# A change to a kernel

A Trainium2 kernel in raw Bass. Each change is traced through the code before it is run; then its result is given, and at the end why.

## The inputs

From the reference program:

~~~python
kernel_name = 'mk_lm_tower_d1_tok_ids512_r4_312ec1'
~~~

The reference program's inputs, by name, type and shape:

~~~text
x: int32 [128, 128]
L0_tok_pos_table: float32 [512, 128]
L0_tok_nest_table: float32 [16, 128]
L0_tok_seg_table: float32 [8, 128]
L0_tok_W: float32 [384, 128]
L0_attn_wq: float32 [128, 8, 64]
L0_attn_bq: float32 [8, 64]
L0_attn_wk: float32 [128, 8, 64]
L0_attn_bk: float32 [8, 64]
L0_attn_wv: float32 [128, 8, 64]
L0_attn_bv: float32 [8, 64]
L0_attn_wo: float32 [8, 64, 128]
L0_attn_bo: float32 [128]
L0_ffn_router_w: float32 [8, 128]
L0_ffn_router_b: float32 [8]
L0_ffn_fc1_w: float32 [8, 512, 128]
L0_ffn_fc1_b: float32 [8, 512]
L0_ffn_fc2_w: float32 [8, 128, 256]
L0_ffn_fc2_b: float32 [8, 128]
~~~

## The kernel

This version passes the check below. Parts that the changes do not touch are left out, as marked.

~~~python
import numpy as np
import concourse.bass as bass
from concourse import mybir
from concourse.alu_op_type import AluOpType as ALU
from contextlib import ExitStack
S = 128
D = 128
HEADS, HD = 8, 64
PAIRS = HEADS // 2
NEST, SEG = 16, 8
PARTS = 3
CODES = PARTS * (NEST + SEG)
EXPERTS, HID = 8, 256
D2 = D + EXPERTS
FC1 = 2 * HID
GB = 4
OB = 2 * GB
BLK = 256
PART = D + 2
ROW = 2 * PART
TOKEN, BASE, TARGET = D + 1, PART, ROW - 1
WEIGHT = (ROW - 2, D)
GOES_TO = (TARGET, TOKEN)
W1ROW = 2 * FC1
TOPK = 2
HQ = S // 2
PACK = 2 * S + 2 * HQ
LISTS = TOPK * EXPERTS
XBUFS = 8
WBUFS = 4
MASKED = -1.0e38
EPS = 1e-5
LEAD = 64
SW_LEAD = 16
PER_SEQUENCE = ("project", "probsT0", "probsT1", "mix", "scale1")
def octet_steps(octets_done):
    steps = []
    def late(*step):
        if step[1] + octets_done * (OB if step[0] in PER_SEQUENCE else 2) >= 0:
            steps.append(step)
    for k in range(OB):
        half, n = k // GB, k % GB
# ... lines 43 to 80 left out
            late("route_logits", half - 1)
            late("route_top", half - 1)
            late("route_weight", half - 2)
        late("scatter", half - 3, 2 * n, 2 * n + 2)
        if n == 1:
            steps.append(("residual", half + 1))
        if octets_done == 0:
# ... lines 88 to 92 left out
                steps.append(("b2_parts", k))
    return steps
FINAL = (
    ((("route_rows", -3), ("route_apply", -2), ("route_find", -2), ("route_choose", -2)), (("scatter", -3, 0, 4),)),
    ((("route_ranks", -2), ("route_fill", -2), ("route_weight", -2)), (("scatter", -3, 4, 8),)),
    ((("route_rows", -2), ("route_norm", -1)), (("route_rstd", -1), ("scatter", -2, 0, 4))),
    ((("route_scale", -1), ("route_top", -1), ("route_find", -1)), (("residual", 1), ("scatter", -2, 4, 8))),
    ((("route_choose", -1), ("route_ranks", -1), ("route_fill", -1), ("route_weight", -1)), ()),
    ((("route_rows", -1), ("route_norm", 0)), (("route_rstd", 0), ("scatter", -1, 0, 4))),
    ((("route_scale", 0), ("route_top", 0), ("route_find", 0), ("route_choose", 0)), (("scatter", -1, 4, 8),)),
    ((("route_ranks", 0), ("route_fill", 0), ("route_weight", 0)), ()),
)
def final_steps():
    steps = []
    for k in range(OB):
        if k < GB:
            steps += [("key", 1, k), ("query", 1, k)]
        if k == 0:
            steps.append(("mix", -2))
        steps += [("scores", k), ("scale1", k - 1), ("max", k), ("probsT0", k - 1), ("probsT1", k - 1)]
        if k < GB:
            steps.append(("value", 1, k))
        steps += [("project", k - 2), ("exp", k, 0), ("exp", k, 1), ("mix", k - 1)]
        steps += [*FINAL[k][0], ("scale0", k), *FINAL[k][1]]
    steps += [("scale1", OB - 1), ("route_rows", 0), ("scatter", 0, 0, 4)]
    steps += [("probsT0", OB - 1), ("probsT1", OB - 1), ("project", OB - 2), ("mix", OB - 1), ("project", OB - 1)]
    steps += [(w, 1) for w in ("route_norm", "route_rstd", "route_logits", "route_top", "route_find", "route_choose", "route_ranks", "route_fill",
                               "route_apply", "route_weight", "route_rows")]
    return steps + [("scatter", 1, 0, 4), ("scatter", 0, 4, 8), ("scatter", 1, 4, 8)]
def first_steps():
    steps = [(w, 0) for w in ("onehot", "split", "embed", "embed_add", "embed_r", "vtable", "stats", "rstd")] + [("onehot", 1)]
    steps += [("norm", 0), ("normT", 0), ("embed", 1), ("embed_add", 1), ("embed_r", 1), ("xlo", 0), ("bias", 0)]
    behind = ((("stats", 1), ("rstd", 1)), (("norm", 1), ("normT", 1)), (("xlo", 1),), (("residual", 0),))
    for n in range(PAIRS):
        steps += [(w, 0, n) for w in ("key", "query")] + [*behind[n]]
    return steps + [("vsplit", 0)]
def build(nc, a, out, codes_dram, xs, spare, nseq):
    F32, F32R, BF16, I32 = mybir.dt.float32, mybir.dt.float32r, mybir.dt.bfloat16, mybir.dt.int32
    ACT = mybir.ActivationFunctionType
    AX = mybir.AxisListType.X
    groups = nseq // GB
    octets = nseq // OB
    U32 = mybir.dt.uint32
    NT = nseq * S
    PH = NT // BLK + EXPERTS
    R = NT + BLK
    PR = EXPERTS * (R + BLK)
    TRASH = LISTS + EXPERTS
    ctx = ExitStack()
    with ctx:
        def sb(name, shape, dt=F32):
            return ctx.enter_context(nc.sbuf_tensor(name, shape, dt))
        def sem(name):
            return ctx.enter_context(nc.semaphore(name))
        led = []
        def led_sem(name):
            s = sem(name)
            led.append(s)
            return s
# ... lines 152 to 181 left out
        def scratch(room, parts, cols, dt=F32):
            at = taken[room]
            n = cols // 2 if dt == BF16 else cols
            taken[room] += n
            t = v[room][0:parts].rearrange("p a b -> p (a b)")[:, at:at + n]
            return t if dt == F32 else t.bitcast(dt)
# ... lines 188 to 197 left out
        masked = [sb(f"masked{i}", [S, HEADS, S]) for i in range(2)]
# ... lines 199 to 201 left out
        probs = [sb(f"probs{i}", [S, HEADS, S]) for i in range(2)]
# ... lines 203 to 209 left out
        residual = [sb(f"residual{i}", [S, GB, D2]) for i in range(2)]
# ... lines 211 to 217 left out
        normed2 = [sb(f"normed2_{i}", [S, GB, ROW]) for i in range(2)]
# ... lines 219 to 221 left out
        gap = sb("gap", [S, GB]); gap_exp = sb("gap_exp", [S, GB]); gap_one = sb("gap_one", [S, GB])
        ranks = sb("ranks", [S, 2, TOPK, GB, EXPERTS]); filled = sb("filled", [S, GB + 1, TOPK, EXPERTS])
        rows_f = sb("rows_f", [S, TOPK, GB, EXPERTS]); rows_2 = sb("rows_2", [S, TOPK, GB, EXPERTS]); row_f = sb("row_f", [S, TOPK, GB])
        row = [sb(f"row{i}", [S, TOPK, GB], I32) for i in range(2)]
        ends = sb("ends", [1, LISTS], I32)
        block_no = sb("block_no", [1, PH]); tiles_f = sb("tiles_f", [1, TOPK, EXPERTS]); tiles_i = sb("tiles_i", [1, TOPK, EXPERTS], I32)
        tiles_end = sb("tiles_end", [1, EXPERTS]); passed = masked[0][0:1].rearrange("p a b -> p (a b)")[:, 0:PH * EXPERTS].rearrange("p (t e) -> p t e", e=EXPERTS)
# ... lines 229 to 243 left out
        pad_rows = sb("pad_rows", [S, 2, 2, ROW])
        xt = [t[:].rearrange("p a b -> p (a b)")[:, m * 2 * ROW:(m + 1) * 2 * ROW].rearrange("p (r c) -> p r c", r=2)
              for t in (*v, kT[0]) for m in range(GB * HEADS * HD // (2 * ROW))][0:XBUFS]
        y = [t[:].rearrange("p a b -> p (a b)")[:, m * ROW:(m + 1) * ROW].rearrange("p (r c) -> p r c", r=2)
             for t in (*probs, masked[0]) for m in range(HEADS * S // ROW)][0:XBUFS]
        x3_hi = [xT_hi[0][:, 0:BLK], xT_hi[1][:, 0:BLK]]; x3_lo = [xT_lo[0][:, 0:BLK], xT_lo[1][:, 0:BLK]]
        gate = [masked[1][:, 4 * i:4 * i + 4].rearrange("p (a b) s -> p a (b s)", a=2) for i in range(2)]
        actT = [probsT[:, 4 * i:4 * i + 4].rearrange("p (a b) s -> p a (b s)", a=2) for i in range(2)]
        ps = ctx.enter_context(nc.psum_tensor("ps", [128, 8, 512], F32))
        SCORES, PROBST, MIX, QUERY, KEY, VALUE = 0, 2, 4, 5, 6, 7
# ... lines 254 to 279 left out
        ranks_full = led_sem("ranks_full"); ranks_ready = led_sem("ranks_ready")
        filled_step = led_sem("filled_step"); rows_a = led_sem("rows_a"); rows_b = led_sem("rows_b"); rows_c = led_sem("rows_c")
        row_ready = led_sem("row_ready"); filled_next = led_sem("filled_next"); token_ready = led_sem("token_ready")
        scattered = [[sem(f"scattered{par}_{k}") for k in range(TOPK)] for par in range(2)]
        filled_start = led_sem("filled_start"); ends_ready = led_sem("ends_ready")
        table_own = led_sem("table_own"); table_ready = led_sem("table_ready"); numbers_ready = led_sem("numbers_ready"); experts_ready = led_sem("experts_ready"); low_ready = led_sem("low_ready"); high_ready = led_sem("high_ready")
        xt_in = [led_sem(f"xt_in{i}") for i in range(XBUFS)]
        base_in = [led_sem(f"base_in{i}") for i in range(XBUFS)]
        x3T_full = led_sem("x3T_full"); x3hi_ready = led_sem("x3hi_ready"); x3lo_ready = led_sem("x3lo_ready")
        h1_full = led_sem("h1_full"); h2_full = led_sem("h2_full"); gate_ready = led_sem("gate_ready"); actT_ready = led_sem("actT_ready")
        fc2_full = led_sem("fc2_full"); y_ready = led_sem("y_ready")
        added = [sem(f"added{i}") for i in range(XBUFS)]
        silu_in = led_sem("silu_in")
        s_w1 = sem("s_w1"); s_w2 = sem("s_w2"); s_b1 = sem("s_b1"); s_w1hi = sem("s_w1hi"); s_w1lo = sem("s_w1lo"); s_wrT = sem("s_wrT"); s_psz = sem("s_psz"); tab_full = sem("tab_full"); tab_copied = sem("tab_copied"); s_vtable = sem("s_vtable"); s_masks = sem("s_masks"); rstd_put = led_sem("rstd_put"); s_b2 = sem("s_b2")
        s_zero = sem("s_zero"); wait_carried = sem("wait_carried"); s_trash = sem("s_trash")
        block = ctx.enter_context(nc.Block())
        xs_parts = xs[1].rearrange("n (a c) -> (n a) c", a=2)
        def bank_of(kind, G, opening):
            if not opening:
                return VALUE
            return {"embed": (SCORES, PROBST), "embed_r": (SCORES + 1, PROBST + 1), "normT": (VALUE, MIX)}[kind][G]
        def carry_wait(eng):
            eng.sem_inc(wait_carried, 1)
        XB, H1, H2, YB = [0, 7], [1, 3], [2, 4], [5, 6]
        @block.sync
        def _(sp):
# ... lines 306 to 326 left out
            def load_codes(G, par):
                sp.wait_ge(onehot_ready, LEAD + G - 1)
                sp.dma_start(code_rows[par][0:PARTS * NEST], codes_dram[0:1, bass.ds(G * GB * S, GB * S)].broadcast_to([PARTS * NEST, GB * S])).then_inc(codes_in[par], 16)
                sp.dma_start(code_rows[par][PARTS * NEST:CODES], codes_dram[1:2, bass.ds(G * GB * S, GB * S)].broadcast_to([PARTS * SEG, GB * S])).then_inc(codes_in[par], 16)
# ... lines 331 to 344 left out
            def octet(o, steps):
                for st in steps:
# ... lines 347 to 352 left out
                    if st[0] == "route_norm":
                        G = 2 * o + st[1]
                        sp.wait_ge(h2_ready, LEAD + GB * (G + 1))
                        for k in range(TOPK):
                            sp.wait_ge(scattered[st[1] % 2][k], SW_LEAD + 16 * GB * (o + (st[1] - st[1] % 2) // 2))
                            carry_wait(sp)
                        sp.dma_start(normed2[st[1] % 2][:, :, BASE:BASE + D], h2[st[1] % 2][:, :, 0:D]).then_inc(h2_stored[st[1] % 2], 16)
            def first_rows(i):
                return nc.values_load_multi_w_load_instructions(table[0:1, bass.ds(XBUFS * i, XBUFS)], engines=[mybir.EngineType.SP], min_val=0,
                                                                max_val=PR - BLK, skip_runtime_bounds_check_because="make_table keeps each block inside its list")[1]
            def load_rows(k, i, j, first):
                sp.wait_ge(added[j], SW_LEAD + 32 * i)
                carry_wait(sp)
                sp.dma_start(xt[j], xs[k][bass.ds(first, BLK)].rearrange("(p r) c -> p r c", r=2)).then_inc(xt_in[j], 16)
            def load_part(i, j, part, first):
                if part == 0:
                    sp.wait_ge(added[j], SW_LEAD + 32 * i)
                    carry_wait(sp)
                cols = slice(part * PART, (part + 1) * PART)
                rows = xs[1][bass.ds(first, BLK)].rearrange("(p r) c -> p r c", r=2)
                sp.dma_start(xt[j][:, :, cols], rows[:, :, cols]).then_inc((xt_in, base_in)[part][j], 16)
            load_codes(0, 0)
            load_codes(1, 1)
            sp.dma_start(cd[nseq:nseq + 2 * OB], codes_sb[0:2 * OB]).then_inc(s_codes_more, 16)
# ... lines 377 to 389 left out
            def turn(k, i):
                first = first_rows(i)
                for j in range(XBUFS):
                    load_rows(k, i, j, first[j])
            sp.wait_ge(s_trash, 16 * 16)
            sp.wait_ge(table_ready, LEAD + 1)
            for par in range(2):
                sp.wait_ge(scattered[par][0], SW_LEAD + 16 * GB * octets)
            turn(0, 0)
            with sp.Fori(1, turns) as i:
                turn(0, i)
            for par in range(2):
                sp.wait_ge(scattered[par][1], SW_LEAD + 16 * GB * octets)
            sp.wait_ge(table_ready, LEAD + 2)
            first = first_rows(turns)
            for j in range(XBUFS):
                load_part(turns, j, 0, first[j])
            for j in range(XBUFS):
                sp.wait_ge(added[j], SW_LEAD + 32 * turns)
            for j in range(XBUFS):
                load_part(turns, j, 1, first[j])
            with sp.Fori(turns + 1, TOPK * turns) as i:
                turn(1, i)
            for j in range(XBUFS):
                sp.wait_ge(added[j], SW_LEAD + 32 * (TOPK * PH // XBUFS))
        @block.gpsimd
        def _(pool):
            own = [0]
            def link(ins):
                own[0] += 1
                ins.then_inc(p_own, 1)
                pool.wait_ge(p_own, own[0])
# ... lines 422 to 467 left out
            def step(o, st, opening=False):
                kind, i = st[0], st[1]
                if kind == "rstd":
                    G = 2 * o + i
# ... lines 472 to 477 left out
                elif kind == "route_rstd":
                    G = 2 * o + i
# ... lines 480 to 484 left out
                    pool.tensor_tensor(rstd2[:], var_eps2[:], minus_half[:], ALU.pow).then_inc(rstd2_ready, 1)
                elif kind in ("route_scale", "route_apply"):
                    G = 2 * o + i
                    for k in range(TOPK):
                        pool.wait_ge(scattered[i % 2][k], SW_LEAD + 16 * GB * (o + (i - i % 2) // 2))
                    pool.wait_ge(token_ready, LEAD + G)
                    carry_wait(pool)
                    pool.tensor_scalar(normed2[i % 2][:, :, TOKEN:TOKEN + 1].bitcast(I32), normed2[1 - i % 2][:, :, TOKEN:TOKEN + 1].bitcast(I32),
                                       float(GB * S), None, ALU.add).then_inc(token_ready, 1)
                elif kind == "pad":
                    if i > 0:
                        pool.wait_ge(s_pads_out, i)
                    place = i * 2 * BLK
                    link(pool.iota(pad_rows[:, :, :, TARGET:ROW].bitcast(I32), pattern=[[2 * BLK, 2], [2, 2], [0, 1]],
                                   base=2 * (PR + place) + 1, channel_multiplier=4))
                    pool.iota(pad_rows[:, :, :, TOKEN:TOKEN + 1].bitcast(I32), pattern=[[BLK, 2], [1, 2], [0, 1]], base=NT + place,
                              channel_multiplier=2).then_inc(s_pads, 1)
                elif kind == "scale0":
# ... lines 503 to 521 left out
                elif kind == "residual":
                    G = 2 * o + i
# ... lines 524 to 543 left out
                elif kind == "route_fill":
                    G = 2 * o + i
# ... lines 546 to 557 left out
                elif kind == "scatter":
# ... lines 559 to 562 left out
                    pool.wait_ge(normed2_ready, LEAD + G + 1)
                    pool.wait_ge(h2_stored[par], LEAD + 16 * (o + (i - par) // 2 + 1))
                    carry_wait(pool)
                    for k, j in [divmod(n, GB) for n in range(st[2], st[3])]:
                        pool.indirect_dma_start((xs[0], xs_parts)[k], bass.IndirectOffsetOnAxis(ap=row[par][:, k, j:j + 1].bitcast(U32), axis=0),
                                                normed2[par][:, j, 0:(ROW, PART)[k]], None).then_inc(scattered[par][k], 16)
            pool.wait_ge(s_zero, 1)
            for n, s in enumerate([*scattered[0], *scattered[1], *added]):
                pool.dma_start(spare[n:n + 1], zeros[0:1]).then_inc(s, SW_LEAD)
            pool.wait_ge(s_pool, 1)
            pool.tensor_copy(filled[:, 0], region[:]).then_inc(filled_start, 1)
# ... lines 574 to 593 left out
            for k in range(TOPK):
                with pool.Fori(k * (PH // XBUFS), (k + 1) * (PH // XBUFS)) as i:
                    for j in range(XBUFS):
                        pool.wait_ge(y_ready, LEAD + XBUFS * i + j + 1)
                        carry_wait(pool)
                        for r in range(2):
                            pool.indirect_dma_start((xs_parts, out)[k],
                                                    bass.IndirectOffsetOnAxis(ap=xt[j][:, r, GOES_TO[k]:GOES_TO[k] + 1].bitcast(U32), axis=0),
                                                    y[j][:, r, 0:(PART, D)[k]], None).then_inc(added[j], 16)
        @block.scalar
        def _(act):
            for s in led[0::2]:
# ... lines 606 to 624 left out
            def halve(n, z):
                act.wait_ge(x3T_full, LEAD + n + 1)
                act.wait_ge(h2_full, LEAD + n - 1)
                nc.scalar.copy(x3_hi[z], ps[:, XB[z], 0:BLK]).then_inc(x3hi_ready, 1)
            def weights(n, j, e):
                act.wait_ge(actT_ready, LEAD + 2 * (n - WBUFS + 1))
                carry_wait(act)
                nc.scalar.copy(b1_now[j % WBUFS][:], b1_all[:, bass.ds(e * 4, 4)])
                nc.scalar.copy(w1_now[j % WBUFS][:, FC1:W1ROW], w1_parts[:, bass.ds(e, 1), FC1:W1ROW].bitcast(F32).rearrange("p a c -> p (a c)")).then_inc(low_ready, 1)
            def block_of(n, j, experts, last=False, ahead=True):
                z = j % 2
                act.wait_ge(h1_full, LEAD + n + 1)
                act.wait_ge(actT_ready, LEAD + 2 * (n - 1))
                for f in range(2):
                    nc.scalar.activation(gate[z][:, f], ps[:, H1[z], f * BLK:(f + 1) * BLK], ACT.Silu,
                                         bias=b1_now[j % WBUFS][:, f:f + 1]).then_inc(gate_ready, 1)
                if ahead:
                    weights(n + WBUFS - 1, (j + WBUFS - 1) % XBUFS, (experts >> (3 * j)) & (EXPERTS - 1))
                if not last:
                    halve(n + 2, z)
            def step(o, st, opening=False):
# ... lines 646 to 694 left out
                elif kind == "route_ranks":
                    G = 2 * o + i
# ... lines 697 to 725 left out
            act.wait_ge(experts_ready, LEAD + 1)
            def experts_of(i):
                return act.value_load(table_p[0:1, bass.ds(i, 1)], min_val=0, max_val=EXPERTS ** XBUFS - 1)
            for n in range(2):
                halve(n, n)
            for k in range(TOPK):
                with act.Fori(k * PH // XBUFS, (k + 1) * PH // XBUFS - 1) as i:
                    experts = experts_of(i)
                    for j in range(XBUFS):
                        block_of(XBUFS * i + j, j, experts)
                if k == 0:
                    act.wait_ge(experts_ready, LEAD + TOPK)
                experts = experts_of((k + 1) * PH // XBUFS - 1)
                for j in range(XBUFS):
                    block_of((k + 1) * PH - XBUFS + j, j, experts, last=(k == TOPK - 1 and j >= XBUFS - 2), ahead=(k < TOPK - 1 or j < XBUFS - WBUFS + 1))
        @block.vector
        def _(dve):
            own = [0]
            def link(ins):
                own[0] += 1
                ins.then_inc(s_dve, 1)
                dve.wait_ge(s_dve, own[0])
            V = nc.vector
# ... lines 749 to 799 left out
            def invert(par, e):
                V.reciprocal(inv_sums[par][:, e, 0:4].rearrange("p (a r) -> p a r", a=2), sums[par][:, e, 0:2].unsqueeze(2).broadcast_to([S, 2, 2]))
                return V.reciprocal(inv_sums[par][:, e, 4:6], sums[par][:, e, 2:4])
            def step(o, st, opening=False, final=False):
# ... lines 804 to 941 left out
                elif kind == "route_rows":
                    dve.wait_ge(rows_a, LEAD + G + 1)
                    dve.wait_ge(row_ready, LEAD + G)
                    V.tensor_reduce(row_f[:], rows_2[:], AX, ALU.add).then_inc(rows_b, 1)
                    dve.wait_ge(rows_b, LEAD + G + 1)
                    for k in range(TOPK):
                        dve.wait_ge(scattered[par][k], SW_LEAD + 16 * GB * (o + (i - par) // 2))
                    V.tensor_copy(row[par][:, 0], row_f[:, 0])
                    V.tensor_scalar(row[par][:, 1], row_f[:, 1], 2.0, None, ALU.mult)
                    V.tensor_scalar(normed2[par][:, :, TARGET:ROW].bitcast(I32), row_f[:, 1].unsqueeze(2), 2.0, 1.0,
                                    ALU.mult, ALU.add).then_inc(row_ready, 1)
            def raw_logits(G, par):
                dve.wait_ge(rstd2_ready, LEAD + G + 1)
                V.tensor_tensor(raw[:], h2[par][:, :, D:D2], rstd2[:].unsqueeze(2).broadcast_to([S, GB, EXPERTS]), ALU.mult).then_inc(raw_ready, 1)
            def apply_norm(o, i, par):
                for k in range(TOPK):
                    dve.wait_ge(scattered[par][k], SW_LEAD + 16 * GB * (o + (i - par) // 2))
                for j in range(GB):
                    ins = V.tensor_scalar(normed2[par][:, j, 0:D], h2[par][:, j, 0:D], moments2[:, j, 0:1], rstd2[:, j:j + 1],
                                          ALU.subtract, ALU.mult)
                ins.then_inc(normed2_ready, 1)
            def add_bias(G):
                dve.wait_ge(raw_ready, LEAD + G + 1)
                dve.wait_ge(top_at_ready, LEAD + G)
                V.tensor_tensor(logits[:], raw[:],
                                bias_r[:].unsqueeze(1).broadcast_to([S, GB, EXPERTS]), ALU.add).then_inc(logits_ready, 1)
            def group_turn(o, i):
                return o + (0 if i >= 0 else -1)
            table_steps = [0]
            def link_table(ins):
                table_steps[0] += 1
                ins.then_inc(table_own, 1)
                dve.wait_ge(table_own, LEAD + table_steps[0])
            def count_blocks():
                dve.wait_ge(ends_ready, LEAD + 1)
                link_table(V.tensor_copy(ends_f[:, :, 0:EXPERTS], ends[:].rearrange("p (k e) -> p k e", k=TOPK)))
                link_table(V.tensor_tensor(tiles_f[:], ends_f[:, :, 0:EXPERTS], region[0:1], ALU.subtract))
                link_table(V.tensor_scalar(tiles_i[:], tiles_f[:], float(BLK - 1), None, ALU.add))
                link_table(V.tensor_scalar(tiles_i[:], tiles_i[:], 8, None, ALU.logical_shift_right))
                link_table(V.tensor_copy(tiles_9[:, :, 0:EXPERTS], tiles_i[:]))
                link_table(V.scalar_tensor_tensor(origin[:], tiles_9[:], float(-BLK), ends_f[:], ALU.mult, ALU.add))
                link_table(V.tensor_tensor(apart[:], origin[:, :, 1:EXPERTS + 1], ends_f[:, :, 0:EXPERTS], ALU.subtract))
# ... lines 984 to 999 left out
            def rest(n, z):
                dve.wait_ge(x3hi_ready, LEAD + n + 1)
                V.tensor_tensor(x3_lo[z], ps[:, XB[z], 0:BLK], x3_hi[z].bitcast(F32), ALU.subtract).then_inc(x3lo_ready, 1)
            def give(k, i, j, apart=False):
                dve.wait_ge(fc2_full, LEAD + XBUFS * i + j + 1)
                dve.wait_ge(added[j], SW_LEAD + 32 * i)
                if apart:
                    dve.wait_ge(base_in[j], LEAD + 16)
                for r in range(2):
                    ins = V.scalar_tensor_tensor(y[j][:, r, 0:D], ps[:, YB[j % 2], r * D:(r + 1) * D], xt[j][:, r, WEIGHT[k]:WEIGHT[k] + 1],
                                                 xt[j][:, r, BASE:BASE + D], ALU.mult, ALU.add)
                ins.then_inc(y_ready, 1)
            def block_of(n, j):
                z = j % 2
                dve.wait_ge(h2_full, LEAD + n + 1)
                dve.wait_ge(fc2_full, LEAD + n - 1)
                for f in range(2):
                    dve.wait_ge(gate_ready, LEAD + 2 * n + f + 1)
                    V.scalar_tensor_tensor(actT[z][:, f], ps[:, H2[z], f * BLK:(f + 1) * BLK], b1_now[j % WBUFS][:, 2 + f:3 + f], gate[z][:, f],
                                           ALU.add, ALU.mult).then_inc(actT_ready, 1)
# ... lines 1020 to 1035 left out
            def high_part(j, e):
                V.tensor_copy(w1_now[j % WBUFS][:, 0:FC1], w1_parts[:, bass.ds(e, 1), 0:FC1].bitcast(F32).rearrange("p a c -> p (a c)")).then_inc(high_ready, 1)
            def turn(k, i, before, first=False, last=False):
                apart = first and k > 0
                if last and k == 0:
                    dve.wait_ge(experts_ready, LEAD + TOPK)
                experts = dve.value_load(table_p[0:1, bass.ds(i, 1)], min_val=0, max_val=EXPERTS ** XBUFS - 1)
                for j in range(XBUFS):
                    n = XBUFS * i + j
                    block_of(n, j)
                    if not last or k < TOPK - 1 or j < XBUFS - WBUFS + 1:
                        high_part(j + WBUFS - 1, (experts >> (3 * j)) & (EXPERTS - 1))
                    if j > 0:
                        give(k, i, j - 1, apart)
                    elif not first:
                        give(k, before, XBUFS - 1)
                    if not last or k < TOPK - 1 or j < XBUFS - 2:
                        rest(n + 2, j % 2)
                if apart:
                    dve.wait_ge(base_in[XBUFS - 1], LEAD + 16)
            dve.wait_ge(s_w1hi, EXPERTS)
            dve.wait_ge(experts_ready, LEAD + 1)
            for j in range(WBUFS - 1):
                high_part(j, dve.value_load(table_e[0:1, j:j + 1], min_val=0, max_val=EXPERTS - 1))
            for n in range(2):
                rest(n, n)
            for k in range(TOPK):
                turn(k, k * turns, None, first=True)
                with dve.Fori(k * turns + 1, (k + 1) * turns - 1) as i:
                    turn(k, i, i - 1)
                turn(k, (k + 1) * turns - 1, (k + 1) * turns - 2, last=True)
                give(k, (k + 1) * turns - 1, XBUFS - 1)
        @block.tensor
        def _(pe):
            T = nc.tensor
# ... lines 1071 to 1100 left out
            def three(dst, w_hi_, w_lo_, x_hi_, x_lo_):
                T.matmul(dst, w_hi_, x_hi_, start=True, stop=False)
                T.matmul(dst, w_hi_, x_lo_, start=False, stop=False)
                return T.matmul(dst, w_lo_, x_hi_, start=False, stop=True)
            def turned(e, n):
                bank = ps[:, PROBST + e].rearrange("p (c a q) -> p a c q", c=2, a=2)
                return bank[:, n, :, HQ:S] if n < 2 else bank[0:HQ, n - 2, :, 0:HQ]
# ... lines 1108 to 1253 left out
            def rows_in(n, i, j):
                z = j % 2
                pe.wait_ge(xt_in[j], LEAD + 16 * (i + 1))
                pe.wait_ge(x3lo_ready, LEAD + n - 1)
                for r in range(2):
                    ins = T.transpose(ps[:, XB[z], r * S:(r + 1) * S], xt[j][:, r, 0:D], ident[:])
                ins.then_inc(x3T_full, 1)
            def fc1(i, j, side):
                z, bank, full = j % 2, (H1, H2)[side], (h1_full, h2_full)[side]
                for f in range(2):
                    cols = slice(side * HID + f * 128, side * HID + (f + 1) * 128)
                    lows = slice(FC1 + side * HID + f * 128, FC1 + side * HID + (f + 1) * 128)
                    ins = three(ps[:, bank[z], f * BLK:(f + 1) * BLK], w1_now[j % WBUFS][:, cols], w1_now[j % WBUFS][:, lows],
                                x3_hi[z], x3_lo[z])
                ins.then_inc(full, 1)
            def fc2(n, j, e):
                z = j % 2
                pe.wait_ge(actT_ready, LEAD + 2 * (n + 1))
                pe.wait_ge(y_ready, LEAD + n - 1)
                T.matmul(ps[:, YB[z], 0:2 * D], add_parts[:], b2_parts[:, bass.ds(e, 1)].rearrange("p a r d -> p (a r d)"), start=True, stop=False,
                         skip_group_check=True)
                for r in range(2):
                    for half in range(2):
                        ins = T.matmul(ps[:, YB[z], r * D:(r + 1) * D], actT[z][:, half, r * S:(r + 1) * S],
                                       w2[:, bass.ds(e * 2 * D + half * D, D)], start=False, stop=(half == 1), skip_group_check=True)
                ins.then_inc(fc2_full, 1)
            def block_of(i, j, first=False, last=False):
                n, z = XBUFS * i + j, j % 2
                pe.wait_ge(x3lo_ready, LEAD + n + 1)
                pe.wait_ge(low_ready, LEAD + n + 1)
                pe.wait_ge(high_ready, LEAD + n + 1)
                pe.wait_ge(gate_ready, LEAD + 2 * (n - 1))
                fc1(i, j, 0)
                if not first:
                    e = pe.value_load(table_e[0:1, bass.ds(n - 1, 1)], min_val=0, max_val=EXPERTS - 1)
                pe.wait_ge(actT_ready, LEAD + 2 * (n - 1))
                fc1(i, j, 1)
                if not first:
                    fc2(n - 1, (j - 1) % XBUFS, e)
                if not last:
                    rows_in(n + 2, i + (j + 2) // XBUFS, (j + 2) % XBUFS)
# ... lines 1295 to 1307 left out
            turns = PH // XBUFS
            pe.wait_ge(s_b2, 1)
            pe.wait_ge(table_ready, LEAD + 1)
            for n in range(2):
                rows_in(n, 0, n)
            for k in range(TOPK):
                pe.wait_ge(table_ready, LEAD + k + 1)
                for j in range(XBUFS):
                    block_of(k * turns, j, first=(j == 0))
                with pe.Fori(k * turns + 1, (k + 1) * turns - 1) as i:
                    for j in range(XBUFS):
                        block_of(i, j)
                for j in range(XBUFS):
                    block_of((k + 1) * turns - 1, j, last=(k == TOPK - 1 and j >= XBUFS - 2))
                n = (k + 1) * PH - 1
                e = pe.value_load(table_e[0:1, n:n + 1], min_val=0, max_val=EXPERTS - 1)
                fc2(n, XBUFS - 1, e)
def kernel(**i):
# ... lines 1326 to 1347 left out
    a = {k: nc.dram_tensor("in_" + k, v.shape, mybir.dt.from_np(v.dtype), kind="ExternalInput").ap() for k, v in laid.items()}
    tokens = nseq * S
    out = nc.dram_tensor("out_h", (tokens + (LISTS + EXPERTS) * BLK, D), mybir.dt.float32, kind="ExternalOutput").ap()
    xs = [nc.dram_tensor(f"xs{k}", (EXPERTS * (tokens + 2 * BLK) + k * (LISTS + EXPERTS) * BLK, ROW), mybir.dt.float32, kind="Internal").ap()
          for k in range(TOPK)]
    spare = nc.dram_tensor("spare", (2 * TOPK + XBUFS, D), mybir.dt.float32, kind="Internal").ap()
    codes = nc.dram_tensor("codes", (2, (nseq + 2 * OB) * S), mybir.dt.bfloat16, kind="Internal").ap()
# ... lines 1355 to 1358 left out
~~~

## The check

Each version is built for the chip and then run in the instruction-level simulator with its race detector on. The run must end, and the outputs must be finite and agree with the reference within bounds. A version can fail by a data race, a semaphore race, a deadlock, NaN or inf, wrong values, a read of memory that it has not written, or a refusal by the build. The simulator fills memory that was never written with NaN and refuses most reads of bytes that still belong to an earlier tile.

## Change 1, to the kernel above

~~~diff
--- before.py
+++ after.py
@@ -81,7 +81,7 @@
             late("route_logits", half - 1)
             late("route_top", half - 1)
             late("route_weight", half - 2)
-        late("scatter", half - 3, 2 * n, 2 * n + 2)
+        late("scatter", half - 3, n, n + 1)
         if n == 1:
             steps.append(("residual", half + 1))
         if octets_done == 0:
@@ -93,13 +93,13 @@
                 steps.append(("b2_parts", k))
     return steps
 FINAL = (
-    ((("route_rows", -3), ("route_apply", -2), ("route_find", -2), ("route_choose", -2)), (("scatter", -3, 0, 4),)),
-    ((("route_ranks", -2), ("route_fill", -2), ("route_weight", -2)), (("scatter", -3, 4, 8),)),
-    ((("route_rows", -2), ("route_norm", -1)), (("route_rstd", -1), ("scatter", -2, 0, 4))),
-    ((("route_scale", -1), ("route_top", -1), ("route_find", -1)), (("residual", 1), ("scatter", -2, 4, 8))),
+    ((("route_rows", -3), ("route_apply", -2), ("route_find", -2), ("route_choose", -2)), (("scatter", -3, 0, 2),)),
+    ((("route_ranks", -2), ("route_fill", -2), ("route_weight", -2)), (("scatter", -3, 2, 4),)),
+    ((("route_rows", -2), ("route_norm", -1)), (("route_rstd", -1), ("scatter", -2, 0, 2))),
+    ((("route_scale", -1), ("route_top", -1), ("route_find", -1)), (("residual", 1), ("scatter", -2, 2, 4))),
     ((("route_choose", -1), ("route_ranks", -1), ("route_fill", -1), ("route_weight", -1)), ()),
-    ((("route_rows", -1), ("route_norm", 0)), (("route_rstd", 0), ("scatter", -1, 0, 4))),
-    ((("route_scale", 0), ("route_top", 0), ("route_find", 0), ("route_choose", 0)), (("scatter", -1, 4, 8),)),
+    ((("route_rows", -1), ("route_norm", 0)), (("route_rstd", 0), ("scatter", -1, 0, 2))),
+    ((("route_scale", 0), ("route_top", 0), ("route_find", 0), ("route_choose", 0)), (("scatter", -1, 2, 4),)),
     ((("route_ranks", 0), ("route_fill", 0), ("route_weight", 0)), ()),
 )
 def final_steps():
@@ -118,7 +118,7 @@
     steps += [("probsT0", OB - 1), ("probsT1", OB - 1), ("project", OB - 2), ("mix", OB - 1), ("project", OB - 1)]
     steps += [(w, 1) for w in ("route_norm", "route_rstd", "route_logits", "route_top", "route_find", "route_choose", "route_ranks", "route_fill",
                                "route_apply", "route_weight", "route_rows")]
-    return steps + [("scatter", 1, 0, 4), ("scatter", 0, 4, 8), ("scatter", 1, 4, 8)]
+    return steps + [("scatter", 1, 0, 4)]
 def first_steps():
     steps = [(w, 0) for w in ("onehot", "split", "embed", "embed_add", "embed_r", "vtable", "stats", "rstd")] + [("onehot", 1)]
     steps += [("norm", 0), ("normT", 0), ("embed", 1), ("embed_add", 1), ("embed_r", 1), ("xlo", 0), ("bias", 0)]
@@ -222,7 +222,7 @@
         gap = sb("gap", [S, GB]); gap_exp = sb("gap_exp", [S, GB]); gap_one = sb("gap_one", [S, GB])
         ranks = sb("ranks", [S, 2, TOPK, GB, EXPERTS]); filled = sb("filled", [S, GB + 1, TOPK, EXPERTS])
         rows_f = sb("rows_f", [S, TOPK, GB, EXPERTS]); rows_2 = sb("rows_2", [S, TOPK, GB, EXPERTS]); row_f = sb("row_f", [S, TOPK, GB])
-        row = [sb(f"row{i}", [S, TOPK, GB], I32) for i in range(2)]
+        row = [sb(f"row{i}", [S, GB], I32) for i in range(2)]
         ends = sb("ends", [1, LISTS], I32)
         block_no = sb("block_no", [1, PH]); tiles_f = sb("tiles_f", [1, TOPK, EXPERTS]); tiles_i = sb("tiles_i", [1, TOPK, EXPERTS], I32)
         tiles_end = sb("tiles_end", [1, EXPERTS]); passed = masked[0][0:1].rearrange("p a b -> p (a b)")[:, 0:PH * EXPERTS].rearrange("p (t e) -> p t e", e=EXPERTS)
@@ -244,8 +244,6 @@
         pad_rows = sb("pad_rows", [S, 2, 2, ROW])
         xt = [t[:].rearrange("p a b -> p (a b)")[:, m * 2 * ROW:(m + 1) * 2 * ROW].rearrange("p (r c) -> p r c", r=2)
               for t in (*v, kT[0]) for m in range(GB * HEADS * HD // (2 * ROW))][0:XBUFS]
-        y = [t[:].rearrange("p a b -> p (a b)")[:, m * ROW:(m + 1) * ROW].rearrange("p (r c) -> p r c", r=2)
-             for t in (*probs, masked[0]) for m in range(HEADS * S // ROW)][0:XBUFS]
         x3_hi = [xT_hi[0][:, 0:BLK], xT_hi[1][:, 0:BLK]]; x3_lo = [xT_lo[0][:, 0:BLK], xT_lo[1][:, 0:BLK]]
         gate = [masked[1][:, 4 * i:4 * i + 4].rearrange("p (a b) s -> p a (b s)", a=2) for i in range(2)]
         actT = [probsT[:, 4 * i:4 * i + 4].rearrange("p (a b) s -> p a (b s)", a=2) for i in range(2)]
@@ -280,11 +278,10 @@
         ranks_full = led_sem("ranks_full"); ranks_ready = led_sem("ranks_ready")
         filled_step = led_sem("filled_step"); rows_a = led_sem("rows_a"); rows_b = led_sem("rows_b"); rows_c = led_sem("rows_c")
         row_ready = led_sem("row_ready"); filled_next = led_sem("filled_next"); token_ready = led_sem("token_ready")
-        scattered = [[sem(f"scattered{par}_{k}") for k in range(TOPK)] for par in range(2)]
+        scattered = [sem(f"scattered{par}") for par in range(2)]
         filled_start = led_sem("filled_start"); ends_ready = led_sem("ends_ready")
         table_own = led_sem("table_own"); table_ready = led_sem("table_ready"); numbers_ready = led_sem("numbers_ready"); experts_ready = led_sem("experts_ready"); low_ready = led_sem("low_ready"); high_ready = led_sem("high_ready")
         xt_in = [led_sem(f"xt_in{i}") for i in range(XBUFS)]
-        base_in = [led_sem(f"base_in{i}") for i in range(XBUFS)]
         x3T_full = led_sem("x3T_full"); x3hi_ready = led_sem("x3hi_ready"); x3lo_ready = led_sem("x3lo_ready")
         h1_full = led_sem("h1_full"); h2_full = led_sem("h2_full"); gate_ready = led_sem("gate_ready"); actT_ready = led_sem("actT_ready")
         fc2_full = led_sem("fc2_full"); y_ready = led_sem("y_ready")
@@ -293,7 +290,6 @@
         s_w1 = sem("s_w1"); s_w2 = sem("s_w2"); s_b1 = sem("s_b1"); s_w1hi = sem("s_w1hi"); s_w1lo = sem("s_w1lo"); s_wrT = sem("s_wrT"); s_psz = sem("s_psz"); tab_full = sem("tab_full"); tab_copied = sem("tab_copied"); s_vtable = sem("s_vtable"); s_masks = sem("s_masks"); rstd_put = led_sem("rstd_put"); s_b2 = sem("s_b2")
         s_zero = sem("s_zero"); wait_carried = sem("wait_carried"); s_trash = sem("s_trash")
         block = ctx.enter_context(nc.Block())
-        xs_parts = xs[1].rearrange("n (a c) -> (n a) c", a=2)
         def bank_of(kind, G, opening):
             if not opening:
                 return VALUE
@@ -353,9 +349,8 @@
                     if st[0] == "route_norm":
                         G = 2 * o + st[1]
                         sp.wait_ge(h2_ready, LEAD + GB * (G + 1))
-                        for k in range(TOPK):
-                            sp.wait_ge(scattered[st[1] % 2][k], SW_LEAD + 16 * GB * (o + (st[1] - st[1] % 2) // 2))
-                            carry_wait(sp)
+                        sp.wait_ge(scattered[st[1] % 2], SW_LEAD + 16 * GB * (o + (st[1] - st[1] % 2) // 2))
+                        carry_wait(sp)
                         sp.dma_start(normed2[st[1] % 2][:, :, BASE:BASE + D], h2[st[1] % 2][:, :, 0:D]).then_inc(h2_stored[st[1] % 2], 16)
             def first_rows(i):
                 return nc.values_load_multi_w_load_instructions(table[0:1, bass.ds(XBUFS * i, XBUFS)], engines=[mybir.EngineType.SP], min_val=0,
@@ -364,13 +359,6 @@
                 sp.wait_ge(added[j], SW_LEAD + 32 * i)
                 carry_wait(sp)
                 sp.dma_start(xt[j], xs[k][bass.ds(first, BLK)].rearrange("(p r) c -> p r c", r=2)).then_inc(xt_in[j], 16)
-            def load_part(i, j, part, first):
-                if part == 0:
-                    sp.wait_ge(added[j], SW_LEAD + 32 * i)
-                    carry_wait(sp)
-                cols = slice(part * PART, (part + 1) * PART)
-                rows = xs[1][bass.ds(first, BLK)].rearrange("(p r) c -> p r c", r=2)
-                sp.dma_start(xt[j][:, :, cols], rows[:, :, cols]).then_inc((xt_in, base_in)[part][j], 16)
             load_codes(0, 0)
             load_codes(1, 1)
             sp.dma_start(cd[nseq:nseq + 2 * OB], codes_sb[0:2 * OB]).then_inc(s_codes_more, 16)
@@ -394,20 +382,16 @@
             sp.wait_ge(s_trash, 16 * 16)
             sp.wait_ge(table_ready, LEAD + 1)
             for par in range(2):
-                sp.wait_ge(scattered[par][0], SW_LEAD + 16 * GB * octets)
+                sp.wait_ge(scattered[par], SW_LEAD + 16 * GB * octets)
             turn(0, 0)
             with sp.Fori(1, turns) as i:
                 turn(0, i)
-            for par in range(2):
-                sp.wait_ge(scattered[par][1], SW_LEAD + 16 * GB * octets)
             sp.wait_ge(table_ready, LEAD + 2)
             first = first_rows(turns)
-            for j in range(XBUFS):
-                load_part(turns, j, 0, first[j])
-            for j in range(XBUFS):
+            for j in range(XBUFS - 1):
                 sp.wait_ge(added[j], SW_LEAD + 32 * turns)
             for j in range(XBUFS):
-                load_part(turns, j, 1, first[j])
+                load_rows(1, turns, j, first[j])
             with sp.Fori(turns + 1, TOPK * turns) as i:
                 turn(1, i)
             for j in range(XBUFS):
@@ -485,8 +469,7 @@
                     pool.tensor_tensor(rstd2[:], var_eps2[:], minus_half[:], ALU.pow).then_inc(rstd2_ready, 1)
                 elif kind in ("route_scale", "route_apply"):
                     G = 2 * o + i
-                    for k in range(TOPK):
-                        pool.wait_ge(scattered[i % 2][k], SW_LEAD + 16 * GB * (o + (i - i % 2) // 2))
+                    pool.wait_ge(scattered[i % 2], SW_LEAD + 16 * GB * (o + (i - i % 2) // 2))
                     pool.wait_ge(token_ready, LEAD + G)
                     carry_wait(pool)
                     pool.tensor_scalar(normed2[i % 2][:, :, TOKEN:TOKEN + 1].bitcast(I32), normed2[1 - i % 2][:, :, TOKEN:TOKEN + 1].bitcast(I32),
@@ -495,8 +478,8 @@
                     if i > 0:
                         pool.wait_ge(s_pads_out, i)
                     place = i * 2 * BLK
-                    link(pool.iota(pad_rows[:, :, :, TARGET:ROW].bitcast(I32), pattern=[[2 * BLK, 2], [2, 2], [0, 1]],
-                                   base=2 * (PR + place) + 1, channel_multiplier=4))
+                    link(pool.iota(pad_rows[:, :, :, TARGET:ROW].bitcast(I32), pattern=[[BLK, 2], [1, 2], [0, 1]],
+                                   base=PR + place, channel_multiplier=2))
                     pool.iota(pad_rows[:, :, :, TOKEN:TOKEN + 1].bitcast(I32), pattern=[[BLK, 2], [1, 2], [0, 1]], base=NT + place,
                               channel_multiplier=2).then_inc(s_pads, 1)
                 elif kind == "scale0":
@@ -563,11 +546,11 @@
                     pool.wait_ge(normed2_ready, LEAD + G + 1)
                     pool.wait_ge(h2_stored[par], LEAD + 16 * (o + (i - par) // 2 + 1))
                     carry_wait(pool)
-                    for k, j in [divmod(n, GB) for n in range(st[2], st[3])]:
-                        pool.indirect_dma_start((xs[0], xs_parts)[k], bass.IndirectOffsetOnAxis(ap=row[par][:, k, j:j + 1].bitcast(U32), axis=0),
-                                                normed2[par][:, j, 0:(ROW, PART)[k]], None).then_inc(scattered[par][k], 16)
+                    for j in range(st[2], st[3]):
+                        pool.indirect_dma_start(xs[0], bass.IndirectOffsetOnAxis(ap=row[par][:, j:j + 1].bitcast(U32), axis=0),
+                                                normed2[par][:, j], None).then_inc(scattered[par], 16)
             pool.wait_ge(s_zero, 1)
-            for n, s in enumerate([*scattered[0], *scattered[1], *added]):
+            for n, s in enumerate([*scattered, *added]):
                 pool.dma_start(spare[n:n + 1], zeros[0:1]).then_inc(s, SW_LEAD)
             pool.wait_ge(s_pool, 1)
             pool.tensor_copy(filled[:, 0], region[:]).then_inc(filled_start, 1)
@@ -597,9 +580,9 @@
                         pool.wait_ge(y_ready, LEAD + XBUFS * i + j + 1)
                         carry_wait(pool)
                         for r in range(2):
-                            pool.indirect_dma_start((xs_parts, out)[k],
+                            pool.indirect_dma_start((xs[1], out)[k],
                                                     bass.IndirectOffsetOnAxis(ap=xt[j][:, r, GOES_TO[k]:GOES_TO[k] + 1].bitcast(U32), axis=0),
-                                                    y[j][:, r, 0:(PART, D)[k]], None).then_inc(added[j], 16)
+                                                    xt[j][:, r, (slice(0, ROW), slice(BASE, BASE + D))[k]], None).then_inc(added[j], 16)
         @block.scalar
         def _(act):
             for s in led[0::2]:
@@ -944,18 +927,14 @@
                     dve.wait_ge(row_ready, LEAD + G)
                     V.tensor_reduce(row_f[:], rows_2[:], AX, ALU.add).then_inc(rows_b, 1)
                     dve.wait_ge(rows_b, LEAD + G + 1)
-                    for k in range(TOPK):
-                        dve.wait_ge(scattered[par][k], SW_LEAD + 16 * GB * (o + (i - par) // 2))
-                    V.tensor_copy(row[par][:, 0], row_f[:, 0])
-                    V.tensor_scalar(row[par][:, 1], row_f[:, 1], 2.0, None, ALU.mult)
-                    V.tensor_scalar(normed2[par][:, :, TARGET:ROW].bitcast(I32), row_f[:, 1].unsqueeze(2), 2.0, 1.0,
-                                    ALU.mult, ALU.add).then_inc(row_ready, 1)
+                    dve.wait_ge(scattered[par], SW_LEAD + 16 * GB * (o + (i - par) // 2))
+                    V.tensor_copy(row[par][:], row_f[:, 0])
+                    V.tensor_copy(normed2[par][:, :, TARGET:ROW].bitcast(I32), row_f[:, 1].unsqueeze(2)).then_inc(row_ready, 1)
             def raw_logits(G, par):
                 dve.wait_ge(rstd2_ready, LEAD + G + 1)
                 V.tensor_tensor(raw[:], h2[par][:, :, D:D2], rstd2[:].unsqueeze(2).broadcast_to([S, GB, EXPERTS]), ALU.mult).then_inc(raw_ready, 1)
             def apply_norm(o, i, par):
-                for k in range(TOPK):
-                    dve.wait_ge(scattered[par][k], SW_LEAD + 16 * GB * (o + (i - par) // 2))
+                dve.wait_ge(scattered[par], SW_LEAD + 16 * GB * (o + (i - par) // 2))
                 for j in range(GB):
                     ins = V.tensor_scalar(normed2[par][:, j, 0:D], h2[par][:, j, 0:D], moments2[:, j, 0:1], rstd2[:, j:j + 1],
                                           ALU.subtract, ALU.mult)
@@ -1000,13 +979,10 @@
             def rest(n, z):
                 dve.wait_ge(x3hi_ready, LEAD + n + 1)
                 V.tensor_tensor(x3_lo[z], ps[:, XB[z], 0:BLK], x3_hi[z].bitcast(F32), ALU.subtract).then_inc(x3lo_ready, 1)
-            def give(k, i, j, apart=False):
+            def give(k, i, j):
                 dve.wait_ge(fc2_full, LEAD + XBUFS * i + j + 1)
-                dve.wait_ge(added[j], SW_LEAD + 32 * i)
-                if apart:
-                    dve.wait_ge(base_in[j], LEAD + 16)
                 for r in range(2):
-                    ins = V.scalar_tensor_tensor(y[j][:, r, 0:D], ps[:, YB[j % 2], r * D:(r + 1) * D], xt[j][:, r, WEIGHT[k]:WEIGHT[k] + 1],
+                    ins = V.scalar_tensor_tensor(xt[j][:, r, BASE:BASE + D], ps[:, YB[j % 2], r * D:(r + 1) * D], xt[j][:, r, WEIGHT[k]:WEIGHT[k] + 1],
                                                  xt[j][:, r, BASE:BASE + D], ALU.mult, ALU.add)
                 ins.then_inc(y_ready, 1)
             def block_of(n, j):
@@ -1036,7 +1012,6 @@
             def high_part(j, e):
                 V.tensor_copy(w1_now[j % WBUFS][:, 0:FC1], w1_parts[:, bass.ds(e, 1), 0:FC1].bitcast(F32).rearrange("p a c -> p (a c)")).then_inc(high_ready, 1)
             def turn(k, i, before, first=False, last=False):
-                apart = first and k > 0
                 if last and k == 0:
                     dve.wait_ge(experts_ready, LEAD + TOPK)
                 experts = dve.value_load(table_p[0:1, bass.ds(i, 1)], min_val=0, max_val=EXPERTS ** XBUFS - 1)
@@ -1046,13 +1021,11 @@
                     if not last or k < TOPK - 1 or j < XBUFS - WBUFS + 1:
                         high_part(j + WBUFS - 1, (experts >> (3 * j)) & (EXPERTS - 1))
                     if j > 0:
-                        give(k, i, j - 1, apart)
+                        give(k, i, j - 1)
                     elif not first:
                         give(k, before, XBUFS - 1)
                     if not last or k < TOPK - 1 or j < XBUFS - 2:
                         rest(n + 2, j % 2)
-                if apart:
-                    dve.wait_ge(base_in[XBUFS - 1], LEAD + 16)
             dve.wait_ge(s_w1hi, EXPERTS)
             dve.wait_ge(experts_ready, LEAD + 1)
             for j in range(WBUFS - 1):
~~~

### Trace

**1. The hunks in order.**
- `octet_steps`, `FINAL`, `final_steps`: scatter steps cover 0..4 instead of 0..8.
- `row`: shape `[S, TOPK, GB]` becomes `[S, GB]`.
- `y` views over `probs` and `masked[0]` are removed.
- `scattered`: one semaphore per parity instead of one per parity and choice. `base_in` and `xs_parts` are removed.
- SP `route_norm`: one `scattered` wait.
- SP: `load_part` is removed. The start of the second pass waits on `added[0..6]`, then calls `load_rows(1, turns, j, ...)`.
- Pool: `route_apply` wait, `pad` TARGET values, scatter (only `xs[0]`, whole row), semaphore lead loop, and the final scatter from `xt`.
- DVE: `route_rows` writes unscaled indices, `apply_norm` wait, `give` writes into `xt` and loses the `added` and `base_in` waits, and `turn` loses `apart`.

**2. Scatter step ranges.** In an octet, k runs 0..7 with `half, n = k // GB, k % GB`. For each half, n = 0, 1, 2, 3 gives ranges 0:1, 1:2, 2:3, 3:4, so four DMAs per group. In `FINAL`, groups -3, -2 and -1 each get 0:2 and 2:4. Group 0 gets `("scatter", 0, 0, 4)` after its `route_rows`, and group 1 gets 0:4 at the end. Every group posts 4 × 16 = 64 on `scattered[par]`, which matches `16 * GB` per octet in each wait. The counts agree.

**3. Row and TARGET indices.** Is any index still doubled? `row[par][:]` takes `row_f[:, 0]`, shape `[S, GB]`, matching the new `row`. TARGET takes `row_f[:, 1].unsqueeze(2)`, shape `[S, GB, 1]`, with int32 output. It addresses `xs[1]` in whole rows, and the earlier 2r+1 addressed its second half-row. Pads now give `PR + place + BLK*a + r + 2*p`. With partition 127 and r = 1, the offset reaches 255 within a block, so the range is two blocks. `xs[1]` has `PR` plus `(LISTS + EXPERTS) * BLK` rows. The stores of `pad_rows` are partly left out (`pad_pair`), but the printed formula is consistent with that space.

**4. Contents of the second-pass row.** The first pass scatters `xt[j][:, r, 0:ROW]` to `xs[1]`. It carries the normalized values at 0:D, weight at D, token at D+1, and the updated base. The second pass uses `WEIGHT[1] = D` and `GOES_TO[1] = TOKEN`, both inside that row. Source and destination widths are ROW for k = 0 and D for k = 1. The DMA shapes fit.

**5. `give` in place.** Does losing `added[j]` expose an overwrite? The output is now `xt[j]` itself. A refill waits in `load_rows` for `added[j] >= SW_LEAD + 32 * i`, so the previous scatter of that slot has finished. `give` waits on `fc2_full`, which follows the transpose of the same slot, which follows `pe.wait_ge(xt_in[j], ...)`. The chain carries both load and earlier scatter. The input and output of the `scalar_tensor_tensor` are the same elements, fp32, with one PSUM tensor input. The PSUM rule of one tensor input holds. The scatter waits on `y_ready`. This closes.

**6. Lead loop.** The list is now 2 + 8 = 10 semaphores, and `spare` has `2 * TOPK + XBUFS` = 12 rows. Index n reaches 9, in range. Each `scattered` and `added` still starts at `SW_LEAD`.

**7. Start of the second pass on SP.** The new lines are:
`for j in range(XBUFS - 1): sp.wait_ge(added[j], SW_LEAD + 32 * turns)`
and then `load_rows(1, turns, j, first[j])` for all eight. Each turn adds 2 × 16 = 32 to each `added[j]`. The value `SW_LEAD + 32 * turns` therefore needs slot j's scatter from turn `turns - 1`, the last of the first pass. SP issues no load of turn `turns` until slots 0..6 of that last turn have been scattered.
Question: can slot 6 be scattered before any load of turn `turns`?

**8. PE in the last first-pass turn.** For k = 0, `last=(k == TOPK - 1 and ...)` is False for every j, so each `block_of` ends with `rows_in(n + 2, i + (j + 2) // XBUFS, (j + 2) % XBUFS)`. With i = turns - 1:
- j = 5: `rows_in(..., turns - 1, 7)`. This load needs only `added[7]` of turn turns - 2, so it goes through.
- j = 6: it issues fc1 for slot 6 and `fc2(n - 1, 5, e)`, then `rows_in(n + 2, turns, 0)`. That waits `xt_in[0] >= LEAD + 16 * (turns + 1)`, which is the load of turn `turns`, slot 0.
- j = 7: here stands `fc2(n - 1, 6, e)`, the only fc2 for slot 6.

The PE waits in program order, so fc2 of slot 6 is not issued until slot 0 of turn `turns` is loaded.

**9. Following slot 6 to `added[6]`.** Pool scatters slot 6 after `pool.wait_ge(y_ready, LEAD + XBUFS * i + 6 + 1)`. That increment comes from `give(0, turns - 1, 6)` on DVE, called in the trip j = 7 after `block_of(n, 7)`. `give` waits `fc2_full >= LEAD + XBUFS * i + 7`, the completion of slot 6's fc2. `block_of(n, 7)` on DVE also needs `h2_full` for block 7, which PE likewise has not issued. Neither can occur before step 8's wait passes.

**10. Does another increment free it?** `xt_in[0]` is raised by `load_rows` alone in the printed lines, once per turn by 16, after `led_sem`'s lead. The removed `load_part(turns, j, 0, ...)` waited only on `added[j]` for its own j and raised `xt_in`. Slot 0 therefore used to arrive while slots 6 and 7 were pending, with only the base half held behind all eight. The new code has no such early load. The cycle is: SP waits `added[6]`; Pool waits `y_ready`; DVE waits `fc2_full` and `h2_full`; PE waits `xt_in[0]`; SP must issue that load. All members are in order, with no branch around them.

**11. An ordinary turn, for contrast.** Inside `sp.Fori(1, turns)`, slot 0 of turn i waits `added[0] >= SW_LEAD + 32 * i`. It needs fc2 of slot 0 in turn i - 1, issued in `block_of` at j = 1, long before j = 6. Those turns run, so the first pass proceeds up to its last turn.

**12. The omitted slot 7.** `added[7]` is not in the new wait range, and loads of slots 0..6 read `xs[1]` while slot 7's scatter into `xs[1]` would have no order with them. That would be a DRAM race. Neither side of that pair is reached: the loads stand behind `added[6]`, and slot 7's scatter stands behind a later fc2.

**13. Weighing.** The cycle of steps 8 to 10 holds on every schedule and stops the machine before the possible race of step 12 can execute. Partly omitted parts (`octet`, `step`, `make_table`) cannot issue the missing load for turn `turns`, since its order on SP is printed. The forecast is a hang at the turn from the first expert pass to the second.

Verdict before the run: it deadlocks (chance of passing: 3 in 100).

### Result

The version deadlocked.

~~~text
DeadlockException: Deadlock detected!
simulate(): machine quiescent with 6 timeline(s) still parked — deadlock:
  Core 0: PL waits for DVE, DVE waits for ACT, ACT waits for PE, PE waits for SP, SP waits for PL.
  The program has branches, so an instruction said to be still to come may never run.
  Core 0: PL is stuck at I-1570 (EventSemaphore, just before kernel.py:583): y_ready (Sem217) is 134 and must be >= 135. DVE I-6218 (TensorScalarPtr, kernel.py:985) would add 1, but comes 9 instructions after I-6198, where DVE is stuck; 25 more instructions would add to it.
  Core 0: DVE is stuck at I-6198 (TensorTensor, kernel.py:981): x3hi_ready (Sem210) is 136 and must be >= 137. ACT I-3297 (TensorCopy, kernel.py:611) would add 1, but comes 1 instruction after I-3296, where ACT is stuck; 15 more instructions would add to it.
  Core 0: ACT is stuck at I-3296 (EventSemaphore, just before kernel.py:611): x3T_full (Sem209) is 136 and must be >= 137. PE I-10823 (Matmult, kernel.py:1232) would add 1, but comes 2 instructions after I-10821, where PE is stuck; 23 more instructions would add to it.
  Core 0: PE is stuck at I-10821 (EventSemaphore, just before kernel.py:1232): xt_in0 (Sem201) is 208 and must be >= 224. SP I-446 (DMACopy, kernel.py:361) would add 16, but comes 2 instructions after I-441, where SP is stuck; 1 more instruction would add to it.
  ... the rest is left out
~~~

## Trying a fix

Steps 7 to 10 found it: PE's `xt_in0` 208 against 224 is turn 9's slot 0, and PL's `y_ready` 134 against 135 is slot 6. ACT and DVE stop at `x3T_full` and `x3hi_ready`, 136 against 137. Step 12's missing `added[7]` wait also needs mending.

~~~diff
--- before.py
+++ after.py
@@ -389,5 +389,5 @@
             sp.wait_ge(table_ready, LEAD + 2)
             first = first_rows(turns)
-            for j in range(XBUFS - 1):
+            for j in range(XBUFS):
                 sp.wait_ge(added[j], SW_LEAD + 32 * turns)
             for j in range(XBUFS):
@@ -721,5 +721,8 @@
                 experts = experts_of((k + 1) * PH // XBUFS - 1)
                 for j in range(XBUFS):
-                    block_of((k + 1) * PH - XBUFS + j, j, experts, last=(k == TOPK - 1 and j >= XBUFS - 2), ahead=(k < TOPK - 1 or j < XBUFS - WBUFS + 1))
+                    block_of((k + 1) * PH - XBUFS + j, j, experts, last=(j >= XBUFS - 2), ahead=(k < TOPK - 1 or j < XBUFS - WBUFS + 1))
+                if k < TOPK - 1:
+                    for z in range(2):
+                        halve((k + 1) * PH + z, z)
         @block.vector
         def _(dve):
@@ -1025,5 +1028,5 @@
                     elif not first:
                         give(k, before, XBUFS - 1)
-                    if not last or k < TOPK - 1 or j < XBUFS - 2:
+                    if not last or j < XBUFS - 2:
                         rest(n + 2, j % 2)
             dve.wait_ge(s_w1hi, EXPERTS)
@@ -1039,4 +1042,7 @@
                 turn(k, (k + 1) * turns - 1, (k + 1) * turns - 2, last=True)
                 give(k, (k + 1) * turns - 1, XBUFS - 1)
+                if k < TOPK - 1:
+                    for z in range(2):
+                        rest((k + 1) * PH + z, z)
         @block.tensor
         def _(pe):
@@ -1292,8 +1298,11 @@
                         block_of(i, j)
                 for j in range(XBUFS):
-                    block_of((k + 1) * turns - 1, j, last=(k == TOPK - 1 and j >= XBUFS - 2))
+                    block_of((k + 1) * turns - 1, j, last=(j >= XBUFS - 2))
                 n = (k + 1) * PH - 1
                 e = pe.value_load(table_e[0:1, n:n + 1], min_val=0, max_val=EXPERTS - 1)
                 fc2(n, XBUFS - 1, e)
+                if k < TOPK - 1:
+                    for z in range(2):
+                        rows_in(n + 1 + z, (k + 1) * turns, z)
 def kernel(**i):
     import concourse.bacc as bacc
~~~

PE now issues the first pass's last `fc2` before `rows_in` for blocks 72 and 73, ACT and DVE defer their matching `halve` and `rest`, so all eight scatters can finish. SP then waits for all eight before reading `xs[1]`. Every semaphore keeps its total, and no memory is added. The remaining risk is a fault in the second pass, likely in pad handling in left-out lines, that the deadlock hid. Chance of passing: 86 in 100.

The patched version passed the check.

The pass confirms that the run ends with correct outputs; it was not run on a chip. The patch cures the cycle and keeps change 1, but gives up the `rows_in`, `halve` and `rest` lookahead over the pass boundary. The try says that step 12's missing `added[7]` wait "also needs mending"; no run showed that, since no overlap of bytes was shown. The wait is a precaution; the change's hunks are untested alone.

## Why change 1 failed

The rule comes from the code: a load may wait for the previous pass's last results only if no engine needs that load to produce them. The base kernel ran the same lookahead safely because `load_part(turns, j, 0, first[j])` waited only on its own slot's `added[j]`. A chip would hang too, by the code's waits; the Trainium skill's "Debugging Trainium Hangs" lists unsatisfiable waits as a cause (not run).

The trace in hindsight. Step 8 decided it: PE's slot 6 trip waits for slot 0's next load before PE can issue slot 6's `fc2`.

Step 10 is wrong in one link: "DVE waits `fc2_full` and `h2_full`". DVE stands earlier, in `rest(n + 2, j % 2)`, and ACT, in `halve`, is missing from that cycle.

Step 12's "That would be a DRAM race" is unsupported. With 16384 rows and 8 lists, at most 71 of the 72 blocks are used, so block 71, which is slot 7 of the last turn, is likely surplus; its targets rest on the left-out `make_table`. No pair of overlapping bytes was shown.

The first run stopped before its outputs could be compared, so it does not confirm the values from the in-place `give` and the index changes; the patched version's pass supports them in the simulator only.

To carry over. When a change makes a pass's first loads wait for the previous pass's late results, check whether a consumer engine's lookahead already waits for those loads before producing the results. Follow every engine's program order around that boundary, prefetch helpers such as `rest` and `halve` included.
